# A change to a kernel

A Trainium2 kernel in raw Bass. Each change is traced through the code before it is run; then its result is given, and at the end why.

## The inputs

From the reference program:

~~~python
kernel_name = 'mk_seq_preln_d2_jaxref_r8_991cf0'
~~~

The reference program's inputs, by name, type and shape:

~~~text
L0_attn_x: float32 [1, 2048, 128]
L0_attn_in_proj_w: float32 [128, 512]
L0_attn_conv_w: float32 [256, 1, 4]
L0_attn_conv_b: float32 [256]
L0_attn_x_proj_w: float32 [256, 33]
L0_attn_dt_w: float32 [1, 256]
L0_attn_dt_b: float32 [256]
L0_attn_A_log: float32 [256, 16]
L0_attn_D_param: float32 [256]
L0_attn_out_proj_w: float32 [256, 128]
L0_ffn_shared_w1: float32 [512, 128]
L0_ffn_shared_w2: float32 [128, 512]
L0_ffn_experts_w1: float32 [8, 512, 128]
L0_ffn_experts_w2: float32 [8, 128, 512]
L0_ffn_gate_w: float32 [8, 128]
L1_attn_Wq_w: float32 [128, 128]
L1_attn_Wq_b: float32 [128]
L1_attn_Wk_w: float32 [128, 128]
L1_attn_Wk_b: float32 [128]
L1_attn_Wv_w: float32 [128, 128]
L1_attn_Wv_b: float32 [128]
L1_attn_convq_w: float32 [128, 128, 3]
L1_attn_convq_b: float32 [128]
L1_attn_convk_w: float32 [128, 128, 3]
L1_attn_convk_b: float32 [128]
L1_attn_qproj_w: float32 [128, 256]
L1_attn_qproj_b: float32 [128]
L1_attn_kproj_w: float32 [128, 256]
L1_attn_kproj_b: float32 [128]
L1_attn_tau1_w: float32 [256, 1, 3]
L1_attn_tau1_b: float32 [256]
L1_attn_tau2_w: float32 [16, 256, 1]
L1_attn_tau2_b: float32 [16]
L1_attn_del1_w: float32 [256, 1, 3]
L1_attn_del1_b: float32 [256]
L1_attn_del2_w: float32 [16, 256, 1]
L1_attn_del2_b: float32 [16]
L1_attn_out_w: float32 [128, 128]
L1_attn_out_b: float32 [128]
L1_ffn_W1: float32 [8, 128, 512]
L1_ffn_b1: float32 [8, 512]
L1_ffn_W2: float32 [8, 512, 128]
L1_ffn_b2: float32 [8, 128]
~~~

## The kernel

This version passes the check below. Parts that the changes do not touch are left out, as marked.

~~~python
from contextlib import ExitStack
import concourse.bass as bass
import numpy as np
from concourse import mybir
ALU = mybir.AluOpType
ACT = mybir.ActivationFunctionType
AX = mybir.AxisListType
F32 = mybir.dt.float32
BF16 = mybir.dt.bfloat16
T = 2048
NB = T // 128
NH = 16
# ... lines 13 to 18 left out
QUARTICS = [(-1.4980800786643016, 4.4307959945574575, 7.731348762298392),
# ... lines 20 to 24 left out
    def wait_ge(self, sem, value):
        if value > self.past.get(sem.name, 0):
            self.past[sem.name] = value
            self.e.wait_ge(sem, value)
# ... lines 29 to 38 left out
def pull(gen, n=1):
    for _ in range(n):
        if gen is not None and next(gen, 0) == 0:
            return None
    return gen
# ... lines 44 to 49 left out
def scan_order(p):
# ... lines 51 to 54 left out
    for k in range(-2, NS + 1):
# ... lines 56 to 68 left out
        pull(pgen)
        pull(sgen)
# ... lines 71 to 74 left out
        pull(pgen)
# ... lines 76 to 78 left out
        pull(pgen)
        pull(sgen)
        if inside:
            p["mulW"](k, 1)
        if k % 16 < 5:
            pull(sgen)
# ... lines 85 to 89 left out
        pull(sgen)
        if k >= 17 and k % 16 == 1:
            p["collect"](k // 16 - 1)
        if k == NS:
            pull(K0, 2)
        if 0 <= k - 1 < NS:
            p["sums"](k - 1)
# ... lines 97 to 101 left out
    for step, _ in enumerate(chain(p["epilog"](3), both(p["gates"](3), p["ffn"](3)))):
        if step in (1, 2, 10, 13):
            pull(K0)
        elif step == 8:
            drain(p["tside"](0))
        elif step >= 16:
            lgen = pull(lgen)
# ... lines 109 to 120 left out
    pull(L)
    p["third"]("conv")
    drain(L)
    for stage in ("conv", "taps", "gelu", "evac", "gate"):
# ... lines 125 to 130 left out
    p["third"]("sums")
# ... lines 132 to 151 left out
    for _ in range(n):
        next(gen)
        yield
def beside(a, b):
    while a is not None or b is not None:
        a, b = pull(a), pull(b)
        if a is not None or b is not None:
            yield
def both(a, b):
    while a is not None:
        a = pull(a)
        next(b)
        yield
    yield from b
def late(tc):
    return 2 if tc < 3 else 0
def ready(tc):
    return 0 if tc < 3 else 2
def nothing(*_):
    pass
PROLOG, NORM, EPILOG, GATES, FFN, COMBINE, KSIDE, TSIDE, QSIDE = 42, 5, 10, 5, 41, 12, 8, 2, 7
IDLE = dict(prolog=lambda tc: idle(PROLOG), epilog=lambda tc: idle(EPILOG + ready(tc)),
            gates=lambda tc: idle(GATES + 2 * late(tc) - late(tc) // 2),
            ffn=lambda tc: idle(FFN), later=lambda tc: idle(NORM), combine=lambda: idle(COMBINE), start=nothing,
            kside=lambda c: idle(KSIDE), tside=lambda c: idle(TSIDE), qside=lambda c: idle(QSIDE), early=nothing, first=nothing, ahead=nothing, turned=nothing, keys=nothing, queries=nothing, third=nothing,
            rows=nothing, mulW=nothing, mulB=nothing, scanX=nothing, scanP=nothing, mulC=nothing, clamp=nothing,
            collect=nothing, sums=nothing)
HALVES = 32
# ... lines 180 to 185 stand in the diff
UNITS, LAG_SORTED, RING, AHEAD_PICK = SORTED + LATE, 2, 6, 4
ROW = 129
EARLY_STEPS = range(29, 47)
EARLY = len(EARLY_STEPS)
AHEAD = 4
LAST_FIRST = 32 - EARLY
FIRST = LAST_FIRST + 1 + AHEAD
def early_unit(u):
    return u // 2 % 4, u % 2, u // 8
def first_unit(u):
    u += EARLY
    return u // 2 % 4, u % 2, u // 8
def max_unit(j):
    return j // 2 % 4, j % 2, j // 8
class Slots:
    def __init__(self):
        self.used = 0
    def take(self, n=1):
        self.used += n
        return self.used - n
ATT_IDLE = {name: lambda *_: None for name in (
    "maxima", "finish", "score", "pv", "evac", "turn", "heads", "project", "choose", "weights", "halved", "last", "blank", "ranks",
    "places", "scatter", "stage", "column", "pick", "sorted_up", "sorted_down", "sorted_out", "late_norm", "late_ranks",
    "late_places", "late_scatter", "late_stage", "late_column", "gather", "added", "total")}
def attention_order(p):
    exps, maxs = Slots(), Slots()
    maxs.take(FIRST)
    unit = dict(max=AHEAD, pv=0)
    done = {}
    p["finish"](0, exps.take())
    p["last"]()
# ... lines 217 to 230 left out
    def closing(u):
        G = NG - 1
        if u == 0:
            p["evac"](G)
        elif u == 1:
            p["turn"](G, maxs.take())
        elif u == 2:
            p["heads"](3, maxs.take())
        elif u == 4:
            p["project"](3, maxs.take())
# ... lines 241 to 245 left out
            p["late_ranks"](maxs.take())
        elif u == 10:
            p["late_places"]()
        elif u == 12:
            for i in range(2 * LATE_TOKENS):
                p["late_scatter"](i)
            p["late_stage"]()
        elif 22 <= u < 26:
            p["late_column"](u - 22, maxs.take())
        elif u == SORTED + LAG_SORTED + 1:
            p["gather"]()
        elif u in (39, 41, 43):
            p["added"]((u - 39) // 2)
    def next_pv(G, h):
        behind = 2 if h < 2 or h >= 20 else 3 if h >= 12 else 4
        while unit["pv"] <= HALVES * G + h - behind:
            last, x = divmod(unit["pv"], HALVES)
            p["pv"](last, x // 2, x % 2, done[unit["pv"] // 2])
            unit["pv"] += 1
    def after(G, h):
        q, last = G // 4, G % 4 == 3
        if G < 0:
            return
        if h == 1:
            p["evac"](G)
        elif h == 3:
            p["turn"](G, maxs.take())
        elif last and h == 5:
# ... lines 274 to 280 stand in the diff
        elif G == 12 and h == 2:
            p["places"]()
        elif G == 12 and h % 2 == 0 and h >= 8:
            p["scatter"](0, h // 2 - 4)
        elif G == 13 and h % 2 == 0 and h < 24:
            p["scatter"](1, h // 2)
        elif 4 <= G < 10 and h == 9:
            p["blank"](G - 4)
    for G in range(NG):
        if G < 4:
            p["weights"](2 * G)
            p["weights"](2 * G + 1)
        if G == 4:
            p["halved"]()
        for h in range(HALVES):
            t = HALVES * G + h
            p["score"](G, h // 2, h % 2, exps.take(2))
            done[t // 2] = exps.used
            next_max()
            if unit["max"] < t + 1 + LEAD_MAXIMA:
                next_max()
            if unit["max"] % HALVES == 2 and 0 < unit["max"] < (NG - 1) * HALVES:
                p["finish"](unit["max"] // HALVES, exps.take())
            elif t == (NG - 1) * HALVES - LEAD_MAXIMA + 1:
                p["finish"](NG - 1, exps.take())
            next_pv(G, h)
            after(G - 1, h)
            if G == 14 and h in (27, 30):
# ... lines 309 to 323 left out
def build(nc, A, out):
    with ExitStack() as ctx:
        S = Signals(nc, ctx)
# ... lines 327 to 331 left out
        x_tok = sb("x_tok", [128, NB, 128])
# ... lines 333 to 337 left out
        mv = sb("mv", [128, NB, 2])
        rstd = sb("rstd", [128, NB])
        mhalf = sb("mhalf", [128, NB])
# ... lines 341 to 353 left out
        D2 = sb("D2", [128, 7680])
# ... lines 355 to 422 left out
        with ExitStack() as ph:
# ... lines 424 to 441 left out
            att = sa("att", [128, 512])[:, :]
# ... lines 443 to 450 left out
            xnA = D2[:, 0:ROW * SORTED_TOKENS].rearrange("p (b d) -> p b d", b=SORTED_TOKENS)
# ... lines 452 to 463 left out
            xs = nc.dram_tensor("xs", [128 * UNITS, ROW], F32, kind="Internal").ap()
# ... lines 465 to 471 left out
            ids = sa("ids", [128, UNITS])[:, :]
            blank_ids = sa("blank_ids", [128, UNITS])[:, :]
            idsI = sa("idsI", [128, UNITS], mybir.dt.uint32)[:, :]
            def sort_tiles(nm_, tiles, units):
                return dict(OH=sa("OH" + nm_, [128, tiles + 1, 8], BF16)[:, :, :],
# ... lines 477 to 497 left out
        def max_banks(m):
            return PS[:, 3 + 2 * (m % 2):5 + 2 * (m % 2), :]
        def freed(m):
            return S(f"m_free{m % 2}"), m // 2 + 1
# ... lines 502 to 505 left out
        LEVELED, ZEROED, SORT_TABLES = 44, 46, 52 + UNITS
# ... lines 507 to 521 left out
        def sort_places(e, w, done, n, v, tiles, units, first):
# ... lines 523 to 531 left out
            e.tensor_scalar(held, odd, 12582912.0, None, ALU.subtract).then_inc(done, 1)
# ... lines 533 to 537 left out
            e.tensor_tensor(base, incl, held, ALU.subtract).then_inc(done, 1)
# ... lines 539 to 543 left out
            for r in range(2):
                w.wait_ge(done, n + 15)
                e.tensor_tensor(RO[:, r], v["nb"][:, 4 + r:5 + r, :].to_broadcast([128, tiles, 8]), v["RK"][:, 0:tiles, :],
# ... lines 547 to 549 left out
            for i, half in enumerate((4, 2)):
                w.wait_ge(done, n + 19 + i)
                e.tensor_tensor(RO[:, :, :, 0:half], RO[:, :, :, 0:half], RO[:, :, :, half:2 * half], ALU.add).then_inc(
# ... lines 553 to 557 left out
            e.tensor_tensor(cb, bks[:, 0:units].unsqueeze(2).to_broadcast([128, units, 8]),
                            incl.unsqueeze(1).to_broadcast([128, units, 8]), ALU.subtract).then_inc(done, 1)
# ... lines 560 to 569 left out
        def tensor_program(e):
            w = Waits(e)
            def transposes(bk, xn, done):
                for b in range(4):
                    t = e.transpose(bank(bk)[:, b * 128:(b + 1) * 128], xn[:, b, :], ident[:, :])
# ... lines 575 to 601 left out
            def prolog(tc):
                ts = slice(512 * tc, 512 * tc + 512)
# ... lines 604 to 609 left out
                for g in range(2):
                    gs = slice(128 * g, 128 * g + 128)
# ... lines 612 to 641 left out
            def sums(k):
# ... lines 643 to 693 left out
            def ffn(tc):
                ts = slice(512 * tc, 512 * tc + 512)
# ... lines 696 to 879 left out
            def take_max(m):
                if m >= 2:
                    w.wait_ge(*freed(m - 2))
# ... lines 883 to 886 left out
                return max_banks(m)
# ... lines 888 to 904 left out
            def first(u, m):
                to = take_max(m)
                if u == LAST_FIRST:
# ... lines 908 to 912 left out
                    t.then_inc(S("m_full"), 1)
# ... lines 914 to 920 left out
                t.then_inc(S("m_full"), 1)
            slot = {}
            def maxima(G, j, m):
# ... lines 924 to 934 left out
                t.then_inc(S("m_full"), 1)
# ... lines 936 to 940 left out
            scan_order(IDLE | dict(start=start, prolog=prolog, sums=sums, epilog=epilog, gates=gates, ffn=ffn, later=later,
# ... lines 942 to 952 left out
            def finish(G, s):
# ... lines 954 to 958 left out
            def score(G, kb, n, s):
# ... lines 960 to 965 left out
            def pv(G, kb, n, exps):
                K = 16 * G + kb
                cs = slice(256 * n, 256 * n + 256)
# ... lines 969 to 978 left out
            def turn(G, m):
# ... lines 980 to 983 left out
                t.then_inc(S("m_full"), 1)
                slot["turn"] = m
            def heads(q, m):
                to = take_max(m)
                w.wait_ge(*freed(slot["turn"]))
                for b in range(4):
                    t = e.transpose(to[:, 0, 128 * b:128 * b + 128], at[:, b, :], ident[:, :])
                t.then_inc(S("m_full"), 1)
                slot["heads"] = m
            def project(q, m):
                to = take_max(m)
                w.wait_ge(*freed(slot["heads"]))
                for b in range(4):
                    t = e.matmul(to[:, 0, 128 * b:128 * b + 128], att[:, 128 * b:128 * b + 128], W["out"][:, :],
                                 start=True, stop=True)
                t.then_inc(S("m_full"), 1)
            def ranked(m, OH, tiles):
                to = take_max(m)[:, 0, 0:8 * tiles + 8]
                w.wait_ge(S("tabled"), SORT_TABLES)
                e.matmul(to, below, OH.rearrange("p b x -> p (b x)"), start=True, stop=False)
                for b in range(tiles):
                    n = tiles - b
                    t = e.matmul(to[:, 8 * b + 8:].rearrange("p (b x) -> p b x", b=n), ones,
                                 OH[:, b:b + 1, :].to_broadcast([128, n, 8]), start=False, stop=(n == 1))
                t.then_inc(S("m_full"), 1)
            def ranks(m):
# ... lines 1010 to 1014 left out
            def turned_columns(m, tiles):
# ... lines 1016 to 1018 left out
                t.then_inc(S("m_full"), 1)
# ... lines 1020 to 1036 left out
            def sorted_down(u):
# ... lines 1038 to 1042 left out
                else:
                    w.wait_ge(*freed(slot["max", u]))
# ... lines 1045 to 1049 left out
            attention_order(ATT_IDLE | dict(maxima=maxima, finish=finish, score=score, pv=pv, turn=turn,
                                            heads=heads, project=project, ranks=ranks, late_ranks=late_ranks,
                                            column=column, late_column=late_column, sorted_up=sorted_up,
                                            sorted_down=sorted_down))
        def scalar_program(e):
            w = Waits(e)
            def scaled(i, tc, xn, st, pre):
                w.wait_ge(S(pre + "_shift"), i + 1)
                w.wait_ge(S(pre + "_tp"), i)
                for b in range(4):
                    e.activation(xn[:, b, :], x_tok[:, 4 * tc + b, :], ACT.Identity, bias=shift[:, st + b:st + b + 1],
                                 scale=rstd[:, st + b:st + b + 1]).then_inc(S(pre + "_xn"), 1)
            def start():
                scaled(0, 0, xn1, 0, "p")
                w.wait_ge(S("p_tp"), 1)
                e.activation(XN[:, 0:C], bank(7), ACT.Copy).then_inc(S("p_ln"), 1)
# ... lines 1066 to 1074 left out
                e.activation(row[0:33, :], bank(3)[0:33, :], ACT.Copy).then_inc(S("p_row"), 1)
# ... lines 1076 to 1098 left out
            def prolog(tc):
# ... lines 1100 to 1104 left out
                e.activation(XN[:, 512 * tc:512 * tc + 512], bank(7), ACT.Copy).then_inc(S("p_ln"), 1)
# ... lines 1106 to 1120 left out
                e.activation(row[0:33, :], bank(7)[0:33, :], ACT.Copy).then_inc(S("p_row"), 1)
# ... lines 1122 to 1155 left out
            def epilog(tc):
# ... lines 1157 to 1161 left out
                e.activation(XN[:, 512 * tc:512 * tc + 512], bank(SUM_BANK[tc]), ACT.Copy).then_inc(S("e_ln"), 1)
                yield from idle(2 + ready(tc))
            def gates(tc):
# ... lines 1165 to 1170 left out
                e.activation(gT0[:, :], bank(SUM_BANK[tc])[0:8, :], ACT.Copy).then_inc(S("g_row"), 1)
                yield from idle(2)
            def ffn(tc):
                for n in range(36):
# ... lines 1175 to 1178 left out
                    if n == 7:
                        w.wait_ge(S("mm_down"), 36 * tc + 4)
                        w.wait_ge(S("mm_fold"), tc)
                        e.activation(FO[:, :], down_bank(tc, 0), ACT.Copy).then_inc(S("gated"), 1)
                    yield
                yield from idle(5)
            def later(tc):
# ... lines 1186 to 1190 left out
                e.activation(XN[:, 512 * tc:512 * tc + 512], bank(1 if tc == 2 else 7), ACT.Copy).then_inc(S("p_ln"), 1)
                yield
            def combine():
                for i, cn in enumerate(("convq", "convk")):
# ... lines 1195 to 1197 left out
                    e.activation(wide, bank(7)[:, 0:384], ACT.Copy).then_inc(S("c_evac"), 1)
                    yield from idle(3)
                    w.wait_ge(S("mm_cbias"), i + 1)
                    e.activation(wide, bank(7)[:, 0:384], ACT.Copy).then_inc(S("c_evac"), 1)
# ... lines 1202 to 1237 left out
            def keys(stage):
# ... lines 1239 to 1242 left out
                elif stage == "evac":
# ... lines 1244 to 1292 left out
            def turned():
                w.wait_ge(S("e_full"), 1)
                e.activation(first_nm, bank(2)[0:16, 0:128], ACT.Copy).then_inc(S("e_free"), 1)
            scan_order(IDLE | dict(start=start, prolog=prolog, rows=rows, epilog=epilog, gates=gates, ffn=ffn, later=later,
                                   combine=combine, kside=kside, qside=qside, turned=turned, keys=keys, queries=queries, third=third))
            meet(e, w)
            def last():
                e.activation(rs[:, 0:1], cst[:, 0:1], ACT.Exp).then_inc(S("rs"), 1)
            def finish(G, s):
                if G == 0:
                    return
                w.wait_ge(S("e_full"), s + 1)
                w.wait_ge(S("n3"), 5 * G)
                e.activation(nm, bank(s % 3)[0:16, 0:128], ACT.Copy).then_inc(S("e_free"), 1)
            def evac(G):
                w.wait_ge(S("pv"), 32 * G + 32)
                if G:
                    w.wait_ge(S("m_full"), slot["turn"] + 1)
                e.activation(Oe, bank(7), ACT.Copy).then_inc(S("Oe"), 1)
            def turn(G, m):
                slot["turn"] = m
            def score(G, kb, n, s):
                K = 16 * G + kb
                for hh in range(2):
                    w.wait_ge(S("e_full"), s + hh + 1)
                    if K >= 3:
                        w.wait_ge(S("pv"), 2 * (K - 2))
                    c = 512 * (2 * n + hh)
# ... lines 1321 to 1327 stand in the diff
                             ACT.Copy).then_inc(freed(m)[0], 1)
            def sorted_up(u, s):
                w.wait_ge(S("e_full"), s + 1)
                if u >= 5:
                    w.wait_ge(S("x_full"), u - 4)
                w.wait_ge(S("own"), 2 * u + 2)
                for j in range(4):
                    t = e.activation(HB3[u % 5][:, 128 * j:128 * j + 128], bank(s % 3)[:, 128 * j:128 * j + 128],
# ... lines 1336 to 1342 stand in the diff
            e.memset(xnT[:, 0:1], 0.0).then_inc(S("edge"), 1)
            e.memset(xnT[:, T + 1:T + 2], 0.0).then_inc(S("edge"), 1)
            def norm(i, tc, st, pre, pause=2):
                for b in range(4):
                    e.bn_stats(st6[:, st + b, :], x_tok[:, 4 * tc + b, :]).then_inc(S(pre + "_st"), 1)
                yield
                w.wait_ge(S(pre + "_st"), 8 * i + 4)
                for b in range(4):
                    e.bn_aggr(mv[:, st + b, :], st6[:, st + b, :]).then_inc(S(pre + "_st"), 1)
                yield from idle(pause + 2)
            def start():
                w.wait_ge(S("d_x0"), X_IN)
                drain(norm(0, 0, 0, "p"))
                w.wait_ge(S("d_taps"), W_TAPS)
                e.tensor_tensor(w_cv[:, :, :], w_cv[:, :, :], w_in[:, 0:256].unsqueeze(1).to_broadcast([128, 4, 256]),
                                ALU.mult).then_inc(S("edge"), 1)
                w.wait_ge(S("const"), 11)
                e.tensor_copy(bank(2), starts[:, :]).then_inc(S("edge"), 1)
                w.wait_ge(S("p_row"), 1)
                e.tensor_copy(bank(3), starts[:, :]).then_inc(S("edge"), 1)
                w.wait_ge(S("d_scan"), W_SCAN)
                for g in range(2):
                    w.wait_ge(S("s_abs"), g + 1)
                    e.tensor_scalar(vv2[g], bank(7 - g), w_db[:, g:g + 1], 0.0, ALU.add, ALU.max).then_inc(S("s_vv"), 1)
                first, second, last = QUARTICS[2]
                middle = first * first + second
                square, quartic = HB1[0], HB1[1]
                def factor(r, g):
                    if r:
                        w.wait_ge(S("s_pp"), 2 * r + g - 1)
                    if (r, g) == (2, 1):
                        w.wait_ge(S("s_own"), 2)
                        e.scalar_tensor_tensor(out=pp2[g], in0=quartic, scalar=middle * middle + last, in1=pp2[g],
# ... lines 1376 to 1399 left out
            def prolog(tc):
                Dx = DL[tc % 2]
                w.wait_ge(S("d_x"), X_IN)
                yield from norm(tc, tc, 4 * (tc % 2), "p")
# ... lines 1404 to 1471 left out
            def epilog(tc):
                yield from idle(4)
                xs = x_tok[:, 4 * tc:4 * tc + 4, :].rearrange("p b d -> p (b d)")
                w.wait_ge(S("mm_out"), tc + 1)
                e.tensor_tensor(xs, xs, bank(SUM_BANK[tc]), ALU.add).then_inc(S("x_res"), 1)
                yield
                w.wait_ge(S("x_res"), tc + 1)
                yield from norm(tc, tc, 8 + 4 * (tc % 2), "e", 1)
                yield from idle(1 + ready(tc))
            def gates(tc):
# ... lines 1482 to 1484 left out
                def bc(v):
                    return v.unsqueeze(2).to_broadcast([128, 4, 8])
# ... lines 1487 to 1507 left out
                e.tensor_tensor(mx[:, 2, :], mx[:, 1, :], mx[:, 0, :], ALU.subtract).then_inc(S("gt"), 1)
# ... lines 1509 to 1529 left out
            def ffn(tc):
# ... lines 1531 to 1542 left out
                xs = x_tok[:, 4 * tc:4 * tc + 4, :].rearrange("p b d -> p (b d)")
                w.wait_ge(S("mm_fold"), tc + 1)
                e.tensor_tensor(xs, xs, bank(4 if tc == 3 else SUM_BANK[tc]), ALU.add).then_inc(S("x_ffn"), 1)
                yield from idle(2 if tc == 3 else 1)
            def later(tc):
                w.wait_ge(S("x_ffn"), tc + 1)
                w.wait_ge(S("p_dl"), 8)
                if tc < 3:
                    yield from norm(4 + tc, tc, 4 * (tc % 2), "p")
                else:
                    drain(norm(7, 3, 4, "p"))
                    w.wait_ge(S("p_tp"), 7)
                    w.wait_ge(S("p_pw"), 23)
                    for b in range(4):
                        e.tensor_scalar(xn1[:, b, :], x_tok[:, 12 + b, :], mv[:, 4 + b, 0:1], rstd[:, 4 + b:5 + b],
                                        ALU.subtract, ALU.mult).then_inc(S("p_xn"), 1)
                    yield from idle(NORM)
            def combine():
                for i, (cn, pn) in enumerate((("convq", "qproj"), ("convk", "kproj"))):
# ... lines 1562 to 1571 left out
                    for x in range(2):
                        e.tensor_tensor(ends[:, 2 * i + x:2 * i + x + 1], bias, bank(7)[:, 402 + x:403 + x],
                                        ALU.subtract).then_inc(S("c_bias"), 1)
                    yield
            def parts_of(src, outs, n, done, before):
# ... lines 1577 to 1579 left out
                e.tensor_tensor(src, src, out_[0], ALU.subtract).then_inc(done, 1)
# ... lines 1581 to 1583 left out
                e.tensor_tensor(src, src, out_[1], ALU.subtract).then_inc(done, 1)
# ... lines 1585 to 1634 left out
            def third(stage):
                if stage == "sums":
# ... lines 1637 to 1663 left out
            def first(u, m):
                w.wait_ge(S("m_full"), m + 1)
                if u == LAST_FIRST:
                    e.tensor_copy(mx4[:, 0, :, :, :, 4], max_banks(m)[:, :, 0:8].rearrange("p h (b n) -> p h n b", n=2)).then_inc(freed(m)[0], 1)
                    w.wait_ge(*freed(m))
                    w.wait_ge(*freed(m - 1))
# ... lines 1670 to 1674 left out
                e.tensor_reduce(mx4[:, 0, :, pair, b, c:c + 1], max_banks(m)[:, :, 0:hi - lo], AX.X,
                                ALU.max).then_inc(freed(m)[0], 1)
            slot = {}
            def maxima(G, j, m):
                b, pair, c = max_unit(j)
                w.wait_ge(S("m_full"), m + 1)
                w.wait_ge(S("neg"), G - 1)
                e.tensor_reduce(mx4[:, G % 2, :, pair, b, c:c + 1], max_banks(m), AX.X, ALU.max).then_inc(
                    freed(m)[0], 1)
                if j == HALVES - 1:
                    w.wait_ge(*freed(m))
                    w.wait_ge(*freed(m - 1))
                    w.wait_ge(S("e_full"), slot["finish"] + 1)
                    e.tensor_reduce(mxh, mx4[:, G % 2].rearrange("p h a b c -> p (h a b) c")[:, :, 0:4], AX.X, ALU.max, negate=True).then_inc(S("neg"), 1)
            def turned():
                w.wait_ge(S("e_free"), 1)
                e.tensor_copy(first_n3[:, 0, :], first_nm).then_inc(S("n3"), 1)
                w.wait_ge(S("n3"), 1)
                e.tensor_tensor(first_n1, first_nm, first_n3[:, 0, :], ALU.subtract).then_inc(S("n3"), 1)
                w.wait_ge(S("n3"), 2)
                e.tensor_copy(first_n3[:, 1, :], first_n1).then_inc(S("n3"), 1)
                w.wait_ge(S("n3"), 3)
                e.tensor_tensor(first_n2, first_n1, first_n3[:, 1, :], ALU.subtract).then_inc(S("n3"), 1)
                w.wait_ge(S("n3"), 4)
                e.tensor_copy(first_n3[:, 2, :], first_n2).then_inc(S("n3"), 1)
            scan_order(IDLE | dict(start=start, prolog=prolog, clamp=clamp, scanP=scanP, mulW=mulW, scanX=scanX, collect=collect,
                                   epilog=epilog, gates=gates, ffn=ffn, later=later, combine=combine, kside=kside, qside=qside,
                                   early=early, first=first, ahead=lambda j, m: maxima(1, j, m), turned=turned, keys=keys,
                                   queries=queries, third=third))
            meet(e, w)
            def finish(G, s):
                slot["finish"] = s
            def turn(G, m):
                hg = G % 4
                v7 = max_banks(m)[:, 0, :].rearrange("p (b h c) -> p b h c", b=4, h=4)
                rv = rs[:, :].rearrange("p (b h o) -> p b h o", b=4, h=4)
                w.wait_ge(S("m_full"), m + 1)
                w.wait_ge(S("rs"), 1)
                if G:
                    w.wait_ge(*freed(slot["turn"]))
                slot["turn"] = m
                e.reciprocal(rv, v7[:, :, :, 8:9]).then_inc(S("rs"), 1)
                w.wait_ge(S("rs"), G + 2)
# ... lines 1718 to 1733 stand in the diff
                    for b in range(LATE_TOKENS):
                        e.tensor_scalar(xn3[r][:, b, 0:128], x_tok[:, 12 + b, :], mv[:, 12 + b, 0:1],
                                        rstd[:, 12 + b:13 + b], ALU.subtract, ALU.mult).then_inc(S("h_xn"), 1)
            def choose(q):
                if q < 3:
                    return
                n = 0
                s_, tr, a_, b_ = (sv[:, i, :] for i in range(4))
                xn = xn3[0]
                w.wait_ge(S("h_xn"), 12 + LATE_TOKENS)
                w.wait_ge(S("tabled"), LEVELED)
                e.tensor_tensor(s_, xn[:, :, 0], xn[:, :, 1], ALU.add).then_inc(S("late_place"), 1)
                def count(dst, src, x0, x1, n):
                    x = x1 - x0
                    w.wait_ge(S("late_place"), n)
                    e.tensor_tensor(ck[:, :, 0:x], src.unsqueeze(2).to_broadcast([128, 4, x]), kk[:, :, x0:x1],
                                    ALU.is_ge).then_inc(S("late_place"), 1)
                    w.wait_ge(S("late_place"), n + 1)
                    e.tensor_reduce(dst, ck[:, :, 0:x], AX.X, ALU.add).then_inc(S("late_place"), 1)
                count(a_, s_, 0, 32, n + 1)
                count(b_, a_, 32, 36, n + 3)
                w.wait_ge(S("late_place"), n + 5)
                e.scalar_tensor_tensor(out=tr, in0=b_, scalar=-8.0, in1=a_, op0=ALU.mult, op1=ALU.add).then_inc(
                    S("late_place"), 1)
                w.wait_ge(S("late_place"), n + 6)
                e.tensor_tensor(late_sort["OH"][:, 0:LATE_TOKENS, :], eA[:, :, :], tr.unsqueeze(2).to_broadcast([128, 4, 8]),
                                ALU.is_equal).then_inc(S("one_hot"), 1)
            def late_ranks(m):
                w.wait_ge(S("m_full"), m + 1)
                e.tensor_copy(late_sort["RK"].rearrange("p b x -> p (b x)"),
                              max_banks(m)[:, 0, 0:8 * LATE_TOKENS + 8]).then_inc(freed(m)[0], 1)
                w.wait_ge(*freed(m))
            def late_places():
                w.wait_ge(S("tabled"), SORT_TABLES)
                sort_places(e, w, S("late_place"), 6, late_sort, LATE_TOKENS, LATE, SORTED)
            def column(i, m):
# ... lines 1770 to 1772 left out
                w.wait_ge(S("m_full"), m + 1)
                e.tensor_copy(columns(4 * i, n), max_banks(m)[:, 0, 0:128 * n]).then_inc(S("columns"), 1)
                w.wait_ge(S("columns"), 2 * i + 2)
                e.sem_inc(freed(m)[0], 1)
            def late_column(i, m):
# ... lines 1778 to 1781 left out
                w.wait_ge(S("m_full"), m + 1)
                e.tensor_copy(columns(SORTED + 4 * i, n), max_banks(m)[:, 0, 0:128 * n]).then_inc(S("columns"), 1)
                w.wait_ge(S("columns"), 18 + 2 * i)
                e.sem_inc(freed(m)[0], 1)
            def pick(u):
# ... lines 1787 to 1792 left out
                w.wait_ge(S("b2s"), 1)
# ... lines 1794 to 1797 left out
                if 3 <= u < RING:
                    w.wait_ge(S("e_full"), slot["last score"])
# ... lines 1800 to 1804 left out
            def score(G, kb, n, s):
                slot["last score"] = s + 2
# ... lines 1807 to 1811 left out
            def added(q):
                xs_ = x_tok[:, 4 * q:4 * q + 4, :]
# ... lines 1814 to 1817 left out
            def total():
                xs_ = x_tok[:, 12:16, :]
# ... lines 1820 to 1824 left out
            attention_order(ATT_IDLE | dict(maxima=maxima, finish=finish, turn=turn,
                                            project=project, late_norm=late_norm, choose=choose, late_ranks=late_ranks,
                                            late_places=late_places, column=column, late_column=late_column, pick=pick,
                                            score=score, sorted_down=sorted_down, added=added, total=total))
        def gpsimd_program(e):
# ... lines 1830 to 1837 left out
            e.memset(mhalf[:, :], -0.5).then_inc(S("const"), 1)
# ... lines 1839 to 1841 left out
            def power(i, st, pre, each=3):
                n = each * i
                w.wait_ge(S(pre + "_st"), 8 * i + 8)
                e.tensor_scalar(rstd[:, st:st + 4], mv[:, st:st + 4, 1], 1e-5, None, ALU.add).then_inc(
                    S(pre + "_pw"), 1)
                if each == 3:
                    e.tensor_scalar(shift[:, st:st + 4], mv[:, st:st + 4, 0], -1.0, None, ALU.mult).then_inc(
                        S(pre + "_pw"), 1)
                w.wait_ge(S(pre + "_pw"), n + each - 1)
                e.tensor_tensor(rstd[:, st:st + 4], rstd[:, st:st + 4], mhalf[:, 0:4], ALU.pow).then_inc(
                    S(pre + "_pw"), 1)
                if each == 3:
                    w.wait_ge(S(pre + "_pw"), n + 3)
                    e.tensor_tensor(shift[:, st:st + 4], shift[:, st:st + 4], rstd[:, st:st + 4], ALU.mult).then_inc(
                        S(pre + "_shift"), 1)
            def start():
                power(0, 0, "p")
# ... lines 1859 to 1863 left out
            def prolog(tc):
                yield
                power(tc, 4 * (tc % 2), "p")
# ... lines 1867 to 1875 left out
            def mulB(k):
# ... lines 1877 to 1880 left out
                e.tensor_tensor(wb[k % 4], DU[tc % 2][:, :, :], Bb[k % 3].unsqueeze(1).to_broadcast([128, 2, C]),
                                ALU.mult).then_inc(S("wB"), 1)
            def mulC(k):
# ... lines 1884 to 1886 left out
                e.tensor_tensor(wb[k % 4], pb[k % 2], Cb[k % 3].unsqueeze(1).to_broadcast([128, 2, C]),
# ... lines 1888 to 1898 left out
            def epilog(tc):
                yield from idle(6)
                power(tc, 8 + 4 * (tc % 2), "e")
# ... lines 1902 to 1921 left out
            def later(tc):
                yield
                if tc < 3:
                    power(4 + tc, 4 * (tc % 2), "p")
                else:
                    w.wait_ge(S("p_st"), 64)
                    e.tensor_scalar(rstd[:, 4:8], mv[:, 4:8, 1], 1e-5, None, ALU.add).then_inc(S("p_pw"), 1)
                    w.wait_ge(S("p_pw"), 22)
                    e.tensor_tensor(rstd[:, 4:8], rstd[:, 4:8], mhalf[:, 0:4], ALU.pow).then_inc(S("p_pw"), 1)
# ... lines 1931 to 1974 left out
            scan_order(IDLE | dict(start=start, prolog=prolog, mulB=mulB, mulC=mulC, clamp=clamp, epilog=epilog, ffn=ffn, later=later,
                                   kside=kside, tside=tside, qside=qside))
            meet(e, w)
            def last():
                out_ = [qp[:, k, 0:C + 1] for k in range(3)]
                for c, src, tau, n in ((2, q2, tau2, C), (3, C3[0], tauC, C + 1)):
# ... lines 1981 to 1991 left out
                    e.tensor_tensor(src, src, out_[0], ALU.subtract).then_inc(done, 1)
# ... lines 1993 to 1995 left out
                    e.tensor_tensor(src, src, out_[1], ALU.subtract).then_inc(done, 1)
                    w.wait_ge(done, base + 4)
                    e.tensor_copy(out_[2], src).then_inc(done, 1)
            def finish(G, s):
# ... lines 2000 to 2005 left out
                e.tensor_tensor(n1, nm, n3[:, 0, :], ALU.subtract).then_inc(S("n3"), 1)
# ... lines 2007 to 2009 left out
                e.tensor_tensor(n2, n1, n3[:, 1, :], ALU.subtract).then_inc(S("n3"), 1)
                w.wait_ge(S("n3"), 5 * G + 4)
                e.tensor_copy(n3[:, 2, :], n2).then_inc(S("n3"), 1)
            def turn(G, m):
                if G:
                    return
                for q in range(4):
                    xs = x_tok[:, 4 * q:4 * q + 4, :]
                    e.tensor_tensor(xs, xs, bb[:, 1:2, :].to_broadcast([128, 4, 128]), ALU.add).then_inc(S("x_bias"), 1)
                for x, level in enumerate(LEVELS):
                    e.memset(kk[:, :, x], level).then_inc(S("tabled"), 1)
                for x in range(8):
                    e.memset(eA[:, :, x], float(x)).then_inc(S("tabled"), 1)
                e.memset(zero, 0.0).then_inc(S("tabled"), 1)
                e.iota(own_row, pattern=[[0, 1]], base=0, channel_multiplier=1).then_inc(S("tabled"), 1)
                e.memset(ones, 1.0).then_inc(S("tabled"), 1)
                e.memset(early_sort["OH"][:, SORTED_TOKENS, :], 0.0).then_inc(S("tabled"), 1)
                e.memset(late_sort["OH"][:, LATE_TOKENS, :], 0.0).then_inc(S("tabled"), 1)
                e.memset(below, 1.0).then_inc(S("tabled"), 1)
                w.wait_ge(S("tabled"), 50)
                e.affine_select(out=below, in_=below, compare_op=ALU.is_gt, fill=0.0, base=0, pattern=[[1, 128]],
                                channel_multiplier=-1).then_inc(S("tabled"), 1)
                e.tensor_copy(row_of, own_row).then_inc(S("tabled"), 1)
                for b in range(UNITS):
                    e.memset(bks[:, b:b + 1], float(b)).then_inc(S("tabled"), 1)
                w.wait_ge(S("tabled"), SORT_TABLES)
                e.tensor_scalar(ids, bks, 128.0, row_of, ALU.mult, ALU.add).then_inc(S("tabled"), 1)
                w.wait_ge(S("tabled"), SORT_TABLES + 1)
                e.tensor_scalar(blank_ids, ids, float(YROWS), None, ALU.add).then_inc(S("tabled"), 1)
                for r in range(2):
                    e.tensor_scalar(xn3[r][:, :, 128], ids[:, 0:LATE_TOKENS],
                                    float(2 * 128 * SORTED_TOKENS + 128 * LATE_TOKENS * r), None, ALU.add).then_inc(
                        S("tabled"), 1)
# ... lines 2043 to 2054 stand in the diff
                for b in range(4):
                    e.tensor_scalar(xnA[:, 4 * q + b, 0:128], x_tok[:, 4 * q + b, :], mv[:, 4 * q + b, 0:1],
                                    rstd[:, 4 * q + b:4 * q + b + 1], ALU.subtract, ALU.mult).then_inc(S("h_xn"), 1)
            def choose(q):
                if q == 3:
                    return
                n, done = 14 * q, S("place")
                s_, tr, a_, b_ = (svp[:, i, :] for i in range(4))
                xn, first = xnA[:, 4 * q:4 * q + 4, :], ckp[:, :, 0:4]
                w.wait_ge(S("h_xn"), 4 * q + 4)
                w.wait_ge(S("tabled"), LEVELED)
                e.tensor_tensor(s_, xn[:, :, 0], xn[:, :, 1], ALU.add).then_inc(done, 1)
                w.wait_ge(done, n + 1)
                e.tensor_tensor(ckp, s_.unsqueeze(2).to_broadcast([128, 4, 32]), kk[:, :, 0:32], ALU.subtract).then_inc(
                    done, 1)
                w.wait_ge(done, n + 2)
                e.tensor_scalar(ckp, ckp, 0.0, None, ALU.is_ge).then_inc(done, 1)
                for i, half in enumerate((16, 8, 4, 2)):
                    w.wait_ge(done, n + 3 + i)
                    e.tensor_tensor(ckp[:, :, 0:half], ckp[:, :, 0:half], ckp[:, :, half:2 * half], ALU.add).then_inc(
                        done, 1)
                w.wait_ge(done, n + 7)
                e.tensor_tensor(a_, ckp[:, :, 0], ckp[:, :, 1], ALU.add).then_inc(done, 1)
                w.wait_ge(done, n + 8)
                e.tensor_tensor(first, a_.unsqueeze(2).to_broadcast([128, 4, 4]), kk[:, :, 32:36],
                                ALU.subtract).then_inc(done, 1)
                w.wait_ge(done, n + 9)
                e.tensor_scalar(first, first, 0.0, -8.0, ALU.is_ge, ALU.mult).then_inc(done, 1)
# ... lines 2083 to 2089 left out
                e.tensor_tensor(ckp[:, :, 0:8], eA[:, :, :], tr.unsqueeze(2).to_broadcast([128, 4, 8]),
                                ALU.subtract).then_inc(done, 1)
# ... lines 2092 to 2094 left out
            def ranks(m):
                slot["rank"] = m
            def places():
                w.wait_ge(*freed(slot["rank"]))
                w.wait_ge(S("tabled"), SORT_TABLES)
                w.wait_ge(S("one_hot"), 3)
                sort_places(e, w, S("place"), 42, early_sort, SORTED_TOKENS, SORTED, 0)
            def scatter(r, b):
                w.wait_ge(S("place"), 42 + PLACED)
                w.wait_ge(S("e_free"), slot["last score"] - 2)
                w.wait_ge(S("d_exp"), W_EXPERTS)
                w.wait_ge(S("d_blank"), W_BLANK)
                w.wait_ge(S("h_xn"), 12)
                w.wait_ge(S("tabled"), SORT_TABLES + 7)
                if r and b == 0:
                    w.wait_ge(S("d_xs"), 16 * SORTED_TOKENS)
                    e.tensor_scalar(xnA[:, :, 128], xnA[:, :, 128], float(128 * SORTED_TOKENS), None, ALU.add).then_inc(
                        S("tabled"), 1)
                if r:
                    w.wait_ge(S("tabled"), SORT_TABLES + 8)
                e.indirect_dma_start(xs, bass.IndirectOffsetOnAxis(early_sort["placeI"][:, r, b:b + 1], 0), xnA[:, b, :],
                                     None).then_inc(S("d_xs"), 16)
            def late_scatter(i):
                r, b = divmod(i, LATE_TOKENS)
                w.wait_ge(S("late_place"), 6 + PLACED)
                w.wait_ge(S("h_xn"), 12 + 2 * LATE_TOKENS)
                w.wait_ge(S("d_xs"), 32 * SORTED_TOKENS)
                e.indirect_dma_start(xs, bass.IndirectOffsetOnAxis(late_sort["placeI"][:, r, b:b + 1], 0), xn3[r][:, b, :],
# ... lines 2123 to 2128 left out
            def score(G, kb, n, s):
                slot["last score"] = s + 2
            slot = {}
            attention_order(ATT_IDLE | dict(finish=finish, last=last, turn=turn, project=project, halved=halved, choose=choose, ranks=ranks,
                                            places=places, scatter=scatter, late_scatter=late_scatter,
                                            score=score, sorted_out=sorted_out))
        def sync_program(e):
            w = Waits(e)
            tokens = A["L0_attn_x"].rearrange("o (b p) d -> p (o b) d", p=128)
            e.dma_start(x_tok[:, 0:4, :], tokens[:, 0:4, :]).then_inc(S("d_x0"), 16)
# ... lines 2139 to 2147 left out
            e.dma_start(x_tok[:, 4:16, :], tokens[:, 4:16, :]).then_inc(S("d_x"), 16)
# ... lines 2149 to 2209 left out
            def load_q(qc):
                sl = qc % 2
                qs = slice(512 * qc, 512 * qc + 512)
# ... lines 2213 to 2218 left out
            def kside(c):
# ... lines 2220 to 2223 left out
                for k, g, m in ((0, 0, 3), (1, 3, 2), (2, 5, 1)):
                    e.dma_start(sk[g:g + m, :, a:b].rearrange("g p t -> p g t"),
                                kp[:, k:k + 1, 0:n].to_broadcast([128, m, n])).then_inc(S("d_sk"), 16)
# ... lines 2227 to 2229 left out
                for hh in range(2):
                    w.wait_ge(S("d_sk"), 48 * c + 48)
                    e.dma_start(KS[64 * hh:64 * hh + 48, :, a:b], rows48(sk, hh, slice(a, b))).then_inc(
# ... lines 2233 to 2238 left out
            def keys(stage):
                a, b = RANGE[3]
                if stage == "out":
                    for k, g, m in ((0, 0, 3), (1, 3, 2), (2, 5, 1)):
                        w.wait_ge(S("k_parts"), 16 + 2 * k)
                        e.dma_start(sk[g:g + m, :, a:b].rearrange("g p t -> p g t"),
                                    kp[:, k:k + 1, 0:b - a].to_broadcast([128, m, b - a])).then_inc(S("d_sk"), 16)
                    w.wait_ge(S("ones"), 4)
                    w.wait_ge(S("d_sk"), 192)
                    for hh in range(2):
                        e.dma_start(KS[64 * hh:64 * hh + 48, 0:2, a:b], rows48(sk, hh, slice(a, b))[:, 0:2]).then_inc(
                            S("d_key3"), 16)
                elif stage == "rest":
                    w.wait_ge(S("d_sd"), 64)
                    w.wait_ge(S("d_key2"), KEY_ROWS)
                    for hh in range(2):
                        e.dma_start(KS[64 * hh:64 * hh + 48, 2:8, a:b], rows48(sk, hh, slice(a, b))[:, 2:8]).then_inc(
# ... lines 2256 to 2277 left out
            scan_order(IDLE | dict(prolog=prolog, rows=rows, gates=gates, ffn=ffn, kside=kside, qside=qside,
                                   turned=lambda: group_rows(0, first_n3), keys=keys))
            meet(e, w)
            def last():
# ... lines 2282 to 2284 left out
            def finish(G, s):
# ... lines 2286 to 2296 left out
            def halved():
                w.wait_ge(S("tabled"), ZEROED)
                e.dma_start(xs.rearrange("(b p) d -> p b d", p=128)[:, :, 0:128],
                            zero.to_broadcast([128, UNITS, 128])).then_inc(S("d_blank"), 16)
            def blank(i):
                w.wait_ge(S("tabled"), SORT_TABLES + 2)
                a, b = 8 * i, min(8 * i + 8, UNITS)
                e.dma_start(xs.rearrange("(b p) d -> p b d", p=128)[:, a:b, 128:129],
                            blank_ids[:, a:b].unsqueeze(2), allow_slow_non_contiguous=True).then_inc(S("d_blank"), 16)
            def stage(i):
# ... lines 2307 to 2310 left out
                e.dma_start(staged[i % 2][:, 0:n, :], xs[512 * i:512 * i + 128 * n, :].rearrange(
                    "(b p) d -> p b d", p=128)).then_inc(S(f"d_stage{i % 2}"), 16)
            def late_stage():
                w.wait_ge(S("d_xs"), 32 * SORTED_TOKENS + 32 * LATE_TOKENS)
                w.wait_ge(S("pv"), 32 * NG)
                e.dma_start(staged3, xs[128 * SORTED:128 * UNITS, :].rearrange("(b p) d -> p b d", p=128)).then_inc(
# ... lines 2317 to 2325 left out
            def added(q):
                w.wait_ge(S("added"), 2 * q + 2)
                e.dma_start(ov[:, 4 * q:4 * q + 4, :], x_tok[:, 4 * q:4 * q + 4, :]).then_inc(S("d_out"), 16)
            def total():
# ... lines 2330 to 2333 left out
                e.dma_start(ov[:, 12:16, :], x_tok[:, 12:16, :]).then_inc(S("d_out"), 16)
            attention_order(ATT_IDLE | dict(finish=finish, last=last, weights=weights, halved=halved, blank=blank, stage=stage,
# ... lines 2336 to 2353 left out
def kernel(**inputs):
# ... lines 2355 to 2359 left out
    lay = dict(a)
# ... lines 2361 to 2398 left out
~~~

## The check

Each version is built for the chip and then run in the instruction-level simulator with its race detector on. The run must end, and the outputs must be finite and agree with the reference within bounds. A version can fail by a data race, a semaphore race, a deadlock, NaN or inf, wrong values, a read of memory that it has not written, or a refusal by the build. The simulator fills memory that was never written with NaN and refuses most reads of bytes that still belong to an earlier tile.

## Change 1, to the kernel above

~~~diff
--- before.py
+++ after.py
@@ -180,6 +180,7 @@
 LEAD_MAXIMA = 10
 LAG = 3
 WARM = 14
+SUMMED = 2
 BOTH = 16
 SORTED_TOKENS, LATE_TOKENS = 12, 4
 SORTED, LATE = 2 * SORTED_TOKENS + 7, 2 * LATE_TOKENS + 7
@@ -274,7 +275,7 @@
             p["heads"](q, maxs.take())
         elif last and h == 7:
             p["project"](q, maxs.take())
-        elif last and h == 12:
+        elif last and h == (28 if q < SUMMED else 12):
             p["choose"](q)
         elif q == 2 and last and h == 16:
             p["ranks"](maxs.take())
@@ -1321,7 +1322,12 @@
                     e.activation(Pt[K % 3][:, c:c + 512], bank((s + hh) % 3), ACT.Exp).then_inc(S("e_free"), 1)
             def heads(q, m):
                 w.wait_ge(S("m_full"), m + 1)
+                w.wait_ge(S("h_xn"), 4 * min(q, SUMMED))
                 e.activation(att, max_banks(m)[:, 0, :], ACT.Copy).then_inc(freed(m)[0], 1)
+            def project(q, m):
+                if q < SUMMED:
+                    w.wait_ge(S("m_full"), m + 1)
+                    e.activation(att, max_banks(m)[:, 0, :], ACT.Copy).then_inc(freed(m)[0], 1)
             def ranks(m):
                 w.wait_ge(S("m_full"), m + 1)
                 e.activation(early_sort["RK"].rearrange("p b x -> p (b x)"), max_banks(m)[:, 0, 0:8 * SORTED_TOKENS + 8],
@@ -1336,7 +1342,7 @@
                                      ACT.Relu, bias=own[u % RING][:, 512 + j:513 + j])
                 t.then_inc(S("e_free"), 1)
             slot = {}
-            attention_order(ATT_IDLE | dict(finish=finish, last=last, score=score, evac=evac, turn=turn, heads=heads, ranks=ranks,
+            attention_order(ATT_IDLE | dict(finish=finish, last=last, score=score, evac=evac, turn=turn, heads=heads, project=project, ranks=ranks,
                                             sorted_up=sorted_up))
         def vector_program(e):
             w = Waits(e)
@@ -1718,16 +1724,18 @@
                 e.tensor_tensor(at[:, :, 32 * hg:32 * hg + 32].rearrange("p b (h r) -> p b h r", h=4), v7[:, :, :, 0:8],
                                 rv.to_broadcast([128, 4, 4, 8]), ALU.mult).then_inc(freed(m)[0], 1)
             def project(q, m):
+                if q < SUMMED:
+                    return
                 xs = x_tok[:, 4 * q:4 * q + 4, :]
                 w.wait_ge(S("m_full"), m + 1)
                 w.wait_ge(S("x_bias"), q + 1)
                 e.tensor_tensor(xs, xs, max_banks(m)[:, 0, :].rearrange("p (b d) -> p b d", b=4), ALU.add).then_inc(
                     freed(m)[0], 1)
                 w.wait_ge(*freed(m))
-                pull(norm(q, q, 4 * q, "h"), 2)
+                pull(norm(q - SUMMED, q, 4 * q, "h"), 2)
             def late_norm():
-                w.wait_ge(S("h_pw"), 8)
-                w.wait_ge(S("h_st"), 32)
+                w.wait_ge(S("h_pw"), 8 - 2 * SUMMED)
+                w.wait_ge(S("h_st"), 32 - 8 * SUMMED)
                 w.wait_ge(S("d_blank"), W_BLANK)
                 w.wait_ge(S("h_xn"), 12)
                 for r in range(2):
@@ -2043,12 +2051,49 @@
             def halved():
                 w.wait_ge(S("d_exp"), W_EXPERTS)
                 e.tensor_scalar(T2[:, :, 512:640], b2raw, 0.5, None, ALU.mult).then_inc(S("b2s"), 1)
+            def folded_from(sums, n):
+                for half in (32, 16, 8, 4, 2, 1):
+                    w.wait_ge(S("h_sum"), n)
+                    e.tensor_tensor(sums[:, :, 0:half], sums[:, :, 0:half], sums[:, :, half:2 * half], ALU.add).then_inc(
+                        S("h_sum"), 1)
+                    n += 1
+            def normed_rows(q, m):
+                a, n = slice(4 * q, 4 * q + 4), 20 * q
+                xs, xn, sums = x_tok[:, a, :], xnA[:, a, 0:128], att.rearrange("p (b d) -> p b d", b=4)
+                w.wait_ge(*freed(m))
+                w.wait_ge(S("x_bias"), q + 1)
+                e.tensor_tensor(xs, xs, sums, ALU.add).then_inc(S("h_sum"), 1)
+                w.wait_ge(S("h_sum"), n + 1)
+                e.tensor_tensor(sums[:, :, 0:64], xs[:, :, 0:64], xs[:, :, 64:128], ALU.add).then_inc(S("h_sum"), 1)
+                folded_from(sums, n + 2)
+                w.wait_ge(S("h_sum"), n + 8)
+                e.tensor_scalar(mv[:, a, 0], sums[:, :, 0], 1.0 / 128.0, None, ALU.mult).then_inc(S("h_sum"), 1)
+                w.wait_ge(S("b2s"), 1)
+                w.wait_ge(S("h_sum"), n + 9)
+                e.tensor_tensor(xn, xs, mv[:, a, 0:1].to_broadcast([128, 4, 128]), ALU.subtract).then_inc(S("h_sum"), 1)
+                w.wait_ge(S("h_sum"), n + 10)
+                e.tensor_tensor(sums, xn, xn, ALU.mult).then_inc(S("h_sum"), 1)
+                w.wait_ge(S("h_sum"), n + 11)
+                e.tensor_tensor(sums[:, :, 0:64], sums[:, :, 0:64], sums[:, :, 64:128], ALU.add).then_inc(S("h_sum"), 1)
+                folded_from(sums, n + 12)
+                w.wait_ge(S("h_sum"), n + 18)
+                e.tensor_scalar(rstd[:, a], sums[:, :, 0], 1.0 / 128.0, 1e-5, ALU.mult, ALU.add).then_inc(S("h_sum"), 1)
+                w.wait_ge(S("h_sum"), n + 19)
+                e.tensor_tensor(rstd[:, a], rstd[:, a], mhalf[:, 0:4], ALU.pow).then_inc(S("h_sum"), 1)
+                w.wait_ge(S("h_sum"), n + 20)
+                e.tensor_tensor(xn, xn, rstd[:, a].unsqueeze(2).to_broadcast([128, 4, 128]), ALU.mult).then_inc(
+                    S("h_xn"), 4)
             def project(q, m):
-                power(q, 4 * q, "h", 2)
+                if q < SUMMED:
+                    w.wait_ge(S("tabled"), SORT_TABLES + 4)
+                    e.tensor_copy(xnA[:, 4 * q:4 * q + 4, 128], ids[:, 4 * q:4 * q + 4]).then_inc(S("tabled"), 1)
+                    normed_rows(q, m)
+                    return
+                power(q - SUMMED, 4 * q, "h", 2)
                 if q == 3:
                     return
-                w.wait_ge(S("h_pw"), 2 * q + 2)
-                w.wait_ge(S("h_st"), 8 * q + 8)
+                w.wait_ge(S("h_pw"), 2 * (q - SUMMED) + 2)
+                w.wait_ge(S("h_st"), 8 * (q - SUMMED) + 8)
                 w.wait_ge(S("b2s"), 1)
                 w.wait_ge(S("tabled"), SORT_TABLES + 4)
                 e.tensor_copy(xnA[:, 4 * q:4 * q + 4, 128], ids[:, 4 * q:4 * q + 4]).then_inc(S("tabled"), 1)
~~~

### Trace

1. The hunks, in order.
- `SUMMED = 2` is a new constant.
- `choose(q)` moves from h 12 to h 28 for q 0 and 1.
- Scalar `heads` gains a wait on `h_xn`. A new scalar `project` copies the projection bank into `att` and frees the slot for q < 2. The table gains `project=project`.
- Vector `project` returns for q < 2. Its norm index and the `late_norm` counts shift.
- GpSimd gains `folded_from` and `normed_rows`. Its `project` uses them for q < 2, with semaphore `h_sum` and buffers `att`, `x_tok`, `xnA`, `mv`, `rstd`. `power` takes index q - 2.

2. `choose`. For q = 0, `project(0)` is called at G = 4, h = 7, and `choose(0)` at G = 4, h = 28. For q = 1 the places are G = 8, h 7 and 28. GpSimd `choose` waits `h_xn` at `4 * q + 4`. Those increments now come from one instruction per q, earlier on the same queue, so the wait is reachable. `choose(2)` stays at h = 12 and `ranks` at h = 16. `places` at G = 12, h = 2 is called inside `after(11, ...)` or later, and it waits `one_hot` 3. Nothing here inverts.

3. Life of `att`, first trip.
- Scalar `heads(0, m)` waits `h_xn` 0 and writes `att`.
- Tensor `project` waits `freed(slot["heads"])`, runs four matmuls out of `att`, and increments `m_full` on the last one.
- Scalar `project` waits `m_full` at m + 1, then overwrites `att`. Matmuls complete in program order, as the Trainium skill's TensorE page states, so all four reads are over.
- Its completion increments `freed(m)`. GpSimd `w.wait_ge(*freed(m))` then reads `att`.
- GpSimd reads SBUF only. The PSUM bank was evacuated by ScalarE, which is legal.

4. Next trips. `heads(1)` waits `h_xn` 4, `heads(2)` waits 8, `heads(3)` waits 8. The increment of 4 rides on the last `normed_rows` instruction, issued after a wait for `h_sum` n + 20. Every use of `att` as scratch has therefore finished. For q = 2 and 3 only `heads` writes `att`, and the vector engine reads the PSUM as before.

5. Could `m_free` be met by a wrong increment? `freed(m)` is (m%2, m//2 + 1). `take_max(m)` waits `freed(m - 2)`, so increments of one parity are a chain. Each project slot is still freed once: by scalar for q < 2, by vector otherwise. Vector drops its own `freed(m)` wait for q < 2, and that wait guarded only the norm that is no longer there.

6. `h_sum` for q = 0:
- residual add 1, half sum 2, folds 3 to 8
- mean 9, centred 10, square 11, half sum 12
- folds 13 to 18, variance 19, power 20

The waits are n + 1, n + 2 to n + 7, n + 8, n + 9, n + 10, n + 11, n + 12 to n + 17, n + 18, n + 19, n + 20. With q = 1, n = 20 and the same counts hold. Fold widths go 64, 32, 16, 8, 4, 2, 1, reading `half:2*half`, disjoint from the output. Each read-after-write has its wait.

7. Shifted counts. `norm(0, 2, 8, "h")` waits `h_st` 4 and leaves 8; `norm(1, 3, 12, "h")` waits 12 and leaves 16, which `32 - 16` asks. `power` with each = 2 leaves `h_pw` at 2 and then 4, which `8 - 4` asks. GpSimd at q = 2 waits `h_pw` 2 and `h_st` 8. `h_xn` reaches 4 + 4 + 4 = 12 before `late_norm`.

8. `tabled`. `turn(0)` reaches `SORT_TABLES + 4` (one for `ids`, one for `blank_ids`, two for `xn3`). The three id copies give + 7, which `scatter` waits for.

9. `x_tok` now has a different writer. GpSimd adds the residual after `x_bias` q + 1. Vector `added(q)` reads these rows later. In `late_norm`, vector waits `h_xn` 12, after GpSimd's residual writes. That orders the cross-engine read.

10. Operands. `mv[:, a, 0:1]` broadcasts to [128, 4, 128], and `rstd[:, a].unsqueeze(2)` does too. `ALU.pow` with `mhalf[:, 0:4]` is the form `power` already uses. An increment of 4 on a compute instruction is new in the printed lines. The skill's summary says compute semaphores go by 1, and it does not say that a builder refuses 4. A small risk remains.

11. Wait order for `b2s`. Before, `b2s` was awaited ahead of any `xnA` write. Now, for q = 0, `tensor_copy(xnA[:, 4 * q:4 * q + 4, 128], ids...)` is issued first, and `b2s` is awaited only before `xn` is written. The preceding GpSimd instruction is `halved`, reading `b2raw`. Do the two share bytes? `xnA` is `D2[:, 0:1548]`, and the first id columns are 128, 257, 386 and 515. The line that places `b2raw` is left out. If it covers these columns, this is a write after a read on one engine with no wait. Each core handles its own partitions in sequence, so stale bytes are not the danger, but the detector may object. No printed line shows the overlap.

12. Deadlock? GpSimd `project(0)` needs scalar `project(0)`, which needs the tensor engine's matmuls, which need `heads(0)`; `heads(0)` waits `h_xn` 0. `heads(1)` needs GpSimd `project(0)`, four groups earlier. No cycle appears.

13. Values. The mean is the sum over 128, the variance is the mean of centred squares plus 1e-5, then power -0.5. This is the same normalisation in fp32.

14. Weighing. Every printed count closes. The riskiest new access is the GpSimd reuse of `att`, closed by `w.wait_ge(S("h_xn"), 4 * min(q, SUMMED))`. The open doubt is the id column ahead of `b2s`, which would show as a data race. The printed lines do not establish it, so a narrow pass is forecast.

Verdict before the run: it passes the check (chance of passing: 57 in 100).

### Result

The version failed with a data race.

~~~text
RaceCondition: Single-core race (core 0)
WRITE(D2) without proper synchronization with prior op READ(D2) which is Pool instruction #543, but this WRITE is only synchronized with Pool instructions through #541.
Prior Instruction I-16643 :  PL TensorScalarPtr wait:S[d_exp]>=400 out=[dt.float32@D2_set+2432:[[7680, 128], [640, 8], [1, 128]]] in=[dt.float32@D2_set:[[7680, 128], [1, 1024]], 0.5] op0=AluOpType.mult reverse0=False op1=AluOpType.bypass reverse1=False apply_transpose=False is_tensor_scalar_addr=False is_scalar_tensor_tensor=False is_tensor_tensor_scan=False negate_second_output=False  update:S[b2s]++1
Current Instruction I-16645 :  PL TensorCopy wait:S[tabled]>=102 out=[dt.float32@D2_set+128:[[7680, 128], [129, 4]]] in=[dt.float32@ids_set:[[46, 128], [1, 4]]]  update:S[tabled]++1
~~~

## Why change 1 failed

Another version passed the same check. Against the failing version:

~~~diff
--- before.py
+++ after.py
@@ -2068,7 +2068,6 @@
                 folded_from(sums, n + 2)
                 w.wait_ge(S("h_sum"), n + 8)
                 e.tensor_scalar(mv[:, a, 0], sums[:, :, 0], 1.0 / 128.0, None, ALU.mult).then_inc(S("h_sum"), 1)
-                w.wait_ge(S("b2s"), 1)
                 w.wait_ge(S("h_sum"), n + 9)
                 e.tensor_tensor(xn, xs, mv[:, a, 0:1].to_broadcast([128, 4, 128]), ALU.subtract).then_inc(S("h_sum"), 1)
                 w.wait_ge(S("h_sum"), n + 10)
@@ -2085,6 +2084,7 @@
                     S("h_xn"), 4)
             def project(q, m):
                 if q < SUMMED:
+                    w.wait_ge(S("b2s"), 1)
                     w.wait_ge(S("tabled"), SORT_TABLES + 4)
                     e.tensor_copy(xnA[:, 4 * q:4 * q + 4, 128], ids[:, 4 * q:4 * q + 4]).then_inc(S("tabled"), 1)
                     normed_rows(q, m)
~~~

The rule comes from the message: the checker demands proper synchronization (a wait or an explicit drain) between a Pool read and a later Pool write of the same bytes, even on one queue.

`halved` (I-16643) reads `b2raw`, printed as `D2` columns 0 to 1023, and increments `b2s` on completion. Soon after, `project(0)` waits only `tabled>=102` and issues `e.tensor_copy(xnA[:, 4 * q:4 * q + 4, 128], ids[:, 4 * q:4 * q + 4])` (I-16645). That writes columns 128, 257, 386 and 515, all within 0 to 1023. The `tabled` wait is met by `turn(0)`, which says nothing of `halved`, so it does not order the write after #543. The change placed `w.wait_ge(S("b2s"), 1)` inside `normed_rows`, after this copy. In the passing kernel it stood before the copy.

The repair moves the wait back ahead of the copy. It adds the missing order for the reported pair and still covers the later `xn` write.

On a chip the failing order looks harmless. Both operands start at partition 0 and span 128, so each Q7 core handles the same 16 partitions in both, and the GPSIMD page says a core starts instruction N+1 after finishing its share of N. Only the checker objects; no chip run shows it.

The trace in hindsight. Step 11 found the place and then let it go: "No printed line shows the overlap." It treated the unseen placement of `b2raw` as an open doubt and step 14 forecast a pass over it. The printed code told more. The old GpSimd `project` had `w.wait_ge(S("b2s"), 1)` directly before the `tabled` wait and the same copy, and `halved` is the printed instruction on that queue that increments `b2s`. A Pool wait on Pool's own increment ahead of an `xnA` write points to shared bytes, since `xnA` lies in `D2`. The new branch put that wait behind the copy. Step 11's remark on per-core order holds for the chip but not for the checker.

Step 2 also misplaces `places`: `after(12, 2)` runs in loop trip G = 13, not G = 12. Its conclusion stands. Step 10's doubt about an increment of 4 stands in the passing version too, which the build accepts; that settles nothing about a chip.

To carry over. When a change rewrites a Pool branch, keep each same-queue wait ahead of the first write it guarded, narrow column copies included; a wait on the engine's own increment can mark shared bytes even where the buffer's placement is not printed.
